# A change to a kernel

A Trainium2 kernel in raw Bass. Each change is traced through the code before it is run; then its result is given, and at the end why.

## The inputs

From the reference program:

~~~python
kernel_name = 'mk_macaron_d1_jaxref_r8_6ba0c9'
~~~

The reference program's inputs, by name, type and shape:

~~~text
L0_attn_x: float32 [8, 512, 128]
L0_attn_w_qkv: float32 [384, 128]
L0_attn_w_out: float32 [128, 128]
L0_ffn_cn_w1: float32 [128, 128]
L0_ffn_cn_b1: float32 [128]
L0_ffn_cn_w2: float32 [128, 64]
L0_ffn_cn_b2: float32 [64]
L0_ffn_cn_w3: float32 [64, 32]
L0_ffn_cn_b3: float32 [32]
L0_ffn_cn_w4: float32 [32, 1]
L0_ffn_cn_b4: float32 [1]
L0_ffn_gc_w1: float32 [128, 64]
L0_ffn_gc_b1: float32 [64]
L0_ffn_gc_w2: float32 [64, 32]
L0_ffn_gc_b2: float32 [32]
L0_ffn_gc_w3: float32 [32, 1]
L0_ffn_gc_b3: float32 [1]
L0_ffn_adaptive_range: float32 [1]
~~~

## The kernel

This version passes the check below. Parts that the changes do not touch are left out, as marked.

~~~python
from contextlib import ExitStack
import concourse.bass as bass
from concourse import mybir
P = 128
F32 = mybir.dt.float32
BF16 = mybir.dt.bfloat16
ALU = mybir.AluOpType
ACT = mybir.ActivationFunctionType
AX_X = mybir.AxisListType.X
EPS = 1e-5
BASE_COUPLING = 0.1
GF_SHARE, TF_SHARE = 0.7, 0.3
CYCLES = 3
Q_PARTS = [0, 0, 0, 1, 1, 2]
K_PARTS = [0, 1, 2, 0, 1, 0]
TERMS = len(Q_PARTS)
def macaron_kernel(nc, x, w_qkv, w_out, cn, gc, adaptive_range, cos_t, sin_t, ident_t, out):
    B, S, D = x.shape
    H, DH = 16, D // 16
    T = S // P
    HP = H // 2
    HALF = H // 2
    PAIRS = HALF // 2
    G = B // 4
    HEAD_ROWS = TERMS * DH
    MAX_ROW = 2 * HEAD_ROWS
    ROWS = MAX_ROW + 6
    SCALE = float(DH) ** -0.5
    VC = 32
    (w1, b1, w2, b2, w3, b3, w4, b4), (g1, gb1, g2, gb2, g3, gb3) = cn, gc
    with ExitStack() as ctx:
        def sb(name, shape, dt=F32):
            return ctx.enter_context(nc.sbuf_tensor(name, shape, dt))
        def sem(name):
            return ctx.enter_context(nc.semaphore(name))
        ps = ctx.enter_context(nc.psum_tensor("ps", [P, 8, 512], F32))
        xs = sb("xs", [P, B, T, D])
# ... lines 38 to 44 left out
        b1s, b2s, b3s, b4s = sb("b1s", [P, 1]), sb("b2s", [P, 1]), sb("b3s", [P, 1]), sb("b4s", [P, 1])
# ... lines 46 to 66 left out
        first_parts = big[:, 1, :].bitcast(BF16).rearrange("p (k a s) -> p k a s", k=2, a=4)
# ... lines 68 to 71 left out
        parts = sb("parts", [P, 2, 3, S], BF16)
        qst = sb("qst", [ROWS, 2, HP, S], BF16)
        kst = sb("kst", [ROWS, 2, HP, 2, S], BF16)
        orow = sb("orow", [3, S], BF16)
        vst = sb("vst", [P, 2, T, H, VC])
        nmax = sb("nmax", [P, 2, T, 2, PAIRS])
        nres = sb("nres", [P, T, 2, PAIRS])
        nparts = sb("nparts", [P, T, 2, 3, PAIRS], BF16)
        mrow = sb("mrow", [6 * PAIRS, S], BF16)
        rden = sb("rden", [P, T, H])
        S_ = {}
        for name in (
            "ident_in half_ready ln_var x_in0 x_in1 x_in2 x_in3 w_in w1_in cst_in wc_in st_out setup_dve setup_pool ones_dma ident_ready halves "
            "wT_ready wT_copied ln_stats ln_mv ln_rstd ln_out x_new first_q "
            "xn_ready xT_ready xnT_done q_ready q_done k_ready k_done v_ready v_done swapped rope_a rope_b "
            "rope_c part1 res1 part2 parts_ready fill0 fill1 st_ready st_used s_ready s_used "
            "exp_done pv_ready pv_used pv_step n1 nr1 n2 n3 maxT_ready maxT_done mrow_out0 mrow_out1 "
            "oT_ready oT_rden oT_used on_done onT_ready onT_done proj_ready proj_done kept0 kept1"
        ).split():
            S_[name] = sem(name)
        for g in range(G):
            for name in "T_ready T_copied L1_ready h1_done L2_ready h2_done L3_ready h3_done L4_ready th_done cs0 cs1 cs_ready mul_done upd_dve mul_pool upd_pool gh1_ready gh1_done gh2_ready gh2_done gth_ready gth_done s0_ready half_added".split():
                S_[name, g] = sem(f"{name}_{g}")
        def s(name, g=None):
            return S_[name] if g is None else S_[name, g]
        x_dram = x.rearrange("b (t p) d -> p b t d", p=P)
        out_dram = out.rearrange("b (t p) d -> p b t d", p=P)
        col = lambda v: v.rearrange("(p a) -> p a", a=1)
        def waits_for(eng, semaphore, count):
            if not isinstance(count, int) or count > 0:
                eng.wait_ge(semaphore, count)
        block = ctx.enter_context(nc.Block())
        WC_DMAS = 21
        SWAP_ROWS = PAIRS * DH // 2
        SWAPPED = [(r + SWAP_ROWS) % (2 * SWAP_ROWS) for r in range(2 * SWAP_ROWS)]
        LEAD = H - 4
        LN_CALLS = B // 2
        FILL = 16 * 2 * 2 * TERMS
        def pipeline(eng, iteration):
            for i in (-1, 0, 1):
                iteration(i, i % 2, i, i)
            with eng.Fori(1, B // 2 - 1) as j:
                for q in range(2):
                    iteration(2 * j + q, q, 2, B - 3)
            iteration(B - 2, (B - 2) % 2, B - 2, B - 2)
        def ahead(i, q, u):
            return (i, q, u + LEAD) if u < H - LEAD else (i + 1, 1 - q, u - (H - LEAD))
        def maxima_on(first, last, u):
            return (first >= 0 and last <= B - 1) if u < H - LEAD else (first >= -1 and last <= B - 2)
        def output_T(g, q):
            return oT0[:] if g == 0 and q else oT[:, g]
        def global_out(g, step):
            return ps[:, (g + step) % 2, 0:4]
# ... lines 125 to 128 left out
        def _(sp):
# ... lines 130 to 132 left out
            load_x(0)
            sp.dma_start(ident[:], ident_t).then_inc(s("ident_in"), 16)
            sp.dma_start(w1s[:], w1).then_inc(s("w1_in"), 16)
            sp.dma_start(b1s[:], col(b1)).then_inc(s("w1_in"), 16)
            load_x(1)
            sp.wait_ge(s("setup_dve"), 1)
            jobs = [(w2s[:], w2), (g1s[:], g1), (g2s[:], g2), (g3s[:], g3),
                    (gb1s[:], col(gb1)), (gb2s[:], col(gb2)),
                    (b4s[:], b4.partition_broadcast(P)), (gb3s[:], gb3.partition_broadcast(P)),
                    (ar[:], adaptive_range.partition_broadcast(P))]
            jobs += [(b2s[64 * i:64 * i + 64], col(b2)) for i in range(2)]
            jobs += [(b3s[32 * i:32 * i + 32], col(b3)) for i in range(4)]
            jobs += [(w3s[64 * i:64 * i + 64, 32 * i:32 * i + 32], w3) for i in range(2)]
            jobs += [(w4s[32 * i:32 * i + 32, i:i + 1], w4) for i in range(4)]
            assert len(jobs) == WC_DMAS
            for dst, src in jobs:
                sp.dma_start(dst, src).then_inc(s("wc_in"), 16)
            load_x(2)
            load_x(3)
            sp.dma_start(wnat[:, 3], w_out).then_inc(s("w_in"), 16)
            for j in range(2):
                src = w_qkv[j * D:(j + 1) * D].rearrange("(f hp par d) c -> par f d hp c", f=2, par=2, d=DH)
                for par in range(2):
                    for f in range(2):
                        r = 64 * par + 32 * f
                        sp.dma_start(wnat[r:r + 32, j], src[par, f]).then_inc(s("w_in"), 16)
            sp.dma_start(wnat[:, 2], w_qkv[2 * D:3 * D]).then_inc(s("w_in"), 16)
            sp.dma_start(cosb[:], cos_t).then_inc(s("cst_in"), 16)
            sp.dma_start(sinb[:], sin_t).then_inc(s("cst_in"), 16)
            sp.wait_ge(s("setup_pool"), 1)
            for q in range(2):
                for par in range(2):
                    r = MAX_ROW + 3 * par
                    sp.dma_start(kst[r:r + 3, q, :, par, :], orow[:].unsqueeze(1).to_broadcast([3, HP, S]))\
                        .then_inc(s("ones_dma"), 16)
            def stack_part(q, half, k, part, source=parts):
                pairs = slice(PAIRS * half, PAIRS * (half + 1))
                for par in range(2):
                    for t in range(TERMS):
                        if (Q_PARTS, K_PARTS)[k][t] == part:
                            r = HEAD_ROWS * par + t * DH
                            p0 = 64 * par + PAIRS * DH * half
                            dst = kst[r:r + DH, q, pairs, par, :] if k else qst[r:r + DH, q, pairs, :]
                            sp.dma_start(dst, source[p0:p0 + PAIRS * DH, k, part, :]).then_inc(s(f"fill{half}"), 16)
            def fill(b, q, half):
                if half == 0:
                    sp.wait_ge(s("parts_ready"), 2 * b + 1)
                if not isinstance(b, int) or b >= 2:
                    stack_free(b, half)
                for k in range(2):
                    for part in range(3):
                        stack_part(q, half, k, part)
            def stack_free(b, half):
                sp.wait_ge(s("st_ready"), T * (H * (b - 2) + HALF * (half + 1)))
            def iteration(i, q, first, last):
                if first >= 0 and last <= B - 2:
                    fill(i + 1, 1 - q, 1)
                if first >= 0 and last <= B - 3:
                    fill(i + 2, q, 0)
            for part, done in enumerate((4, 6, 7)):
                sp.wait_ge(s("first_q"), done)
                stack_part(0, 0, 0, part, first_parts)
            for part, done in enumerate(("part1", "part2", "parts_ready")):
                sp.wait_ge(s(done), 1)
                stack_part(0, 0, 1, part)
            for k in (1, 0):
                for part in range(3):
                    stack_part(0, 1, k, part, parts if k else first_parts)
            fill(1, 1, 0)
            pipeline(sp, iteration)
            for b in range(B):
                sp.wait_ge(s("x_new"), B + b + 1)
                sp.dma_start(out_dram[:, b], xs[:, b]).then_inc(s("st_out"), 16)
            sp.wait_ge(s("st_out"), 16 * B)
        @block.gpsimd
        def _(pool):
            nc.gpsimd.memset(minus_half[:], -0.5).then_inc(s("half_ready"), 1)
            def multiply(it, g):
                pool.wait_ge(s("cs_ready", g), it + 1)
                b, k = 4 * g + 3, slice(3 * T, 4 * T)
                for a in range(2):
                    last = nc.gpsimd.tensor_tensor(
                        tmp[:, g, 3, :, 64 * a:64 * a + 64].rearrange("p t (u d) -> p t u d", u=2),
                        st[:, b, :, 64 - 64 * a:128 - 64 * a].rearrange("p t (u d) -> p t u d", u=2),
                        coupling(g, k, a), ALU.mult)
                last.then_inc(s("mul_pool", g), 1)
            def update(it, g):
                multiply(it, g)
                pool.wait_ge(s("mul_pool", g), it + 1)
                nc.gpsimd.tensor_tensor(st[:, 4 * g + 3], st[:, 4 * g + 3], tmp[:, g, 3], ALU.add)\
                    .then_inc(s("upd_pool", g), 1)
            def invert(call, slots):
                pool.wait_ge(s("ln_var"), call + 1)
                nc.gpsimd.tensor_tensor(rstd[:, slots], var[:, slots], minus_half[:, slots], ALU.pow)\
                    .then_inc(s("ln_rstd"), 1)
            def cycles(n):
                with pool.Fori(0, CYCLES - 1) as c:
                    for g in range(G):
                        update(CYCLES * n + c, g)
            def rope_and_split(b, k):
                n = 2 * b + k - 1
                pool.wait_ge(s("q_done" if k == 0 else "k_done"), b + 1)
                nc.gpsimd.tensor_tensor(ra[:], qkf[:, k], cosb[:], ALU.mult).then_inc(s("rope_a"), 1)
                pool.wait_ge(s("swapped"), n + 2)
                nc.gpsimd.tensor_tensor(rb[:], qksw[:, k], sinb[:], ALU.mult).then_inc(s("rope_b"), 1)
                pool.wait_ge(s("rope_a"), n + 1)
                pool.wait_ge(s("rope_b"), n + 1)
                nc.gpsimd.tensor_tensor(rc[:], ra[:], rb[:], ALU.add).then_inc(s("rope_c"), 1)
                if not (k == 0 and isinstance(b, int) and b == 1):
                    for half in range(2):
                        waits_for(pool, s(f"fill{half}"), FILL * b)
                nc.gpsimd.tensor_tensor(parts[:, k, 0], ra[:], rb[:], ALU.add).then_inc(s("part1"), 1)
                pool.wait_ge(s("rope_c"), n + 1)
                pool.wait_ge(s("part1"), n + 1)
                nc.gpsimd.tensor_tensor(rd[:], rc[:], parts[:, k, 0], ALU.subtract).then_inc(s("res1"), 1)
                nc.gpsimd.tensor_tensor(parts[:, k, 1], rc[:], parts[:, k, 0], ALU.subtract).then_inc(s("part2"), 1)
                pool.wait_ge(s("res1"), n + 1)
                pool.wait_ge(s("part2"), n + 1)
                nc.gpsimd.tensor_tensor(parts[:, k, 2], rd[:], parts[:, k, 1], ALU.subtract)\
                    .then_inc(s("parts_ready"), 1)
            def iteration(i, q, first, last):
                if first >= 0 and last <= B - 3:
                    invert(LN_CALLS + i + 2, slice(q, q + 1))
                    rope_and_split(i + 2, 0)
                    rope_and_split(i + 2, 1)
            pool.wait_ge(s("half_ready"), 1)
            for pair in range(LN_CALLS):
                invert(pair, slice(2 * pair, 2 * pair + 2))
            nc.gpsimd.memset(orow[:], 1.0)
            nc.gpsimd.memset(kst[:].rearrange("p q h e c -> p (q h e c)").bitcast(F32), 0.0)\
                .then_inc(s("setup_pool"), 1)
            cycles(0)
            multiply(CYCLES - 1, 0)
            invert(LN_CALLS, slice(0, 1))
            pool.wait_ge(s("cst_in"), 32)
            pool.wait_ge(s("mul_done", 0), 3 * CYCLES)
            rope_and_split(0, 1)
            invert(LN_CALLS + 1, slice(1, 2))
            multiply(CYCLES - 1, 1)
            rope_and_split(1, 0)
            rope_and_split(1, 1)
            pipeline(pool, iteration)
            for pair in range(LN_CALLS):
                invert(LN_CALLS + B + pair, slice(2 * pair, 2 * pair + 2))
            cycles(1)
            for g in range(G):
                multiply(2 * CYCLES - 1, g)
        @block.vector
        def _(dve):
            nc.vector.memset(w3s[:], 0.0)
            nc.vector.memset(w4s[:], 0.0).then_inc(s("setup_dve"), 1)
            nc.vector.memset(vst[:].rearrange("p q t h c -> p (q t h c)"), 0.0).then_inc(s("setup_dve"), 1)
            dve.wait_ge(s("setup_dve"), 2)
            nc.vector.memset(vst[:].rearrange("p q t h c -> p (q t h) c")[:, :, DH:DH + 1], 1.0)\
                .then_inc(s("setup_dve"), 1)
            def token_stats(call, batches, slots):
                for src, k in zip(batches, range(slots.start, slots.stop)):
                    for t in range(T):
                        last = nc.vector.bn_stats(stats[:, k, t], src[:, t])
                last.then_inc(s("ln_stats"), 1)
            def token_variance(call, slots):
                for k in range(slots.start, slots.stop):
                    for t in range(T):
                        last = nc.vector.bn_aggr(mv[:, k, t], stats[:, k, t])
                last.then_inc(s("ln_mv"), 1)
                dve.wait_ge(s("ln_mv"), call + 1)
                nc.vector.tensor_scalar(var[:, slots], mv[:, slots, :, 1], EPS, None, ALU.add)\
                    .then_inc(s("ln_var"), 1)
            def normalise_tokens(src, dst, slot, ready):
                for t in range(T):
                    last = nc.vector.tensor_scalar(dst[:, t], src[:, t], mv[:, slot, t, 0:1], rstd[:, slot, t:t + 1],
                                                   ALU.subtract, ALU.mult)
                last.then_inc(ready, 1)
            def pair_variance(n, pair):
                call, slots = (LN_CALLS + B) * n + pair, slice(2 * pair, 2 * pair + 2)
                if n == 0:
# ... lines 309 to 312 left out
            def pair_normalise(n, pair):
                dve.wait_ge(s("ln_rstd"), (LN_CALLS + B) * n + pair + 1)
                for b in (2 * pair, 2 * pair + 1):
                    normalise_tokens(xs[:, b], st[:, b], b, s("ln_out"))
# ... lines 317 to 322 left out
                nc.vector.tensor_copy(g3r[:], g3s[:].to_broadcast([32, P])).then_inc(s("halves"), 1)
# ... lines 324 to 334 left out
            def multiply(g, k):
                for a in range(2):
                    last = nc.vector.tensor_tensor(
                        tmp[:, g, k, :, 64 * a:64 * a + 64].rearrange("p t (u d) -> p t u d", u=2),
                        st[:, 4 * g + k, :, 64 - 64 * a:128 - 64 * a].rearrange("p t (u d) -> p t u d", u=2),
                        coupling(g, slice(T * k, T * k + T), a), ALU.mult)
                last.then_inc(s("mul_done", g), 1)
# ... lines 342 to 360 left out
            def finish(n, g, k):
                if k < 3:
                    dve.wait_ge(s("mul_done", g), 3 * (CYCLES * (n + 1) - 1) + k + 1)
                else:
                    dve.wait_ge(s("mul_pool", g), CYCLES * (n + 1))
                dve.wait_ge(s("half_added", g), 4 * n + k + 1)
                add_half(tmp[:, g, k], 4 * g + k).then_inc(s("x_new"), 1)
            def cycles(n):
                for c in range(CYCLES - 1):
                    for g in range(G):
                        if c == 0:
                            dve.wait_ge(s("gth_done", g), n + 1)
                            nc.vector.tensor_scalar(s0[:, 4 * g:4 * g + 4], gth[:, 4 * g:4 * g + 4], ar_gf[:],
                                                    BASE_COUPLING, ALU.mult, ALU.add).then_inc(s("s0_ready", g), 1)
                            dve.wait_ge(s("s0_ready", g), n + 1)
                        update(CYCLES * n + c, g)
                        if c == CYCLES - 2:
                            add_state(n, g)
            def row_max(i, q, u, c):
                b, _, h = ahead(i, q, u)
                dve.wait_ge(s("s_ready"), 2 * (b * H + h) + c + 1)
                half, hl = h // HALF, h % HALF
                nc.vector.tensor_reduce(nmax[:, half, 2 * c:2 * c + 2, hl % 2, hl // 2:hl // 2 + 1],
                                        ps[:, 2 + 2 * c:4 + 2 * c, :], AX_X, ALU.max, negate=True)\
                    .then_inc(s("s_used"), 1)
            def split_max(b, half):
                n = 2 * b + half
                dve.wait_ge(s("s_used"), 2 * (b * H + (half + 1) * HALF))
                waits_for(dve, s("maxT_ready"), n)
                m = nmax[:, half]
                nc.vector.tensor_copy(nparts[:, :, :, 0], m).then_inc(s("n1"), 1)
# ... lines 392 to 408 left out
            def residual(i):
                dve.wait_ge(s("proj_ready"), i)
                nc.vector.tensor_tensor(batch_of(xs, i - 1), ps[:, 7, :], batch_of(xs, i - 1), ALU.add)\
                    .then_inc(s("proj_done"), 1)
# ... lines 413 to 416 left out
            def swap(b, k):
                nc.vector.stream_shuffle(qksw[:, k], qkf[:, k], SWAPPED).then_inc(s("swapped"), 1)
            def iteration(i, q, first, last):
                a_on = first >= 0 and last <= B - 3
                b = i + 2
                tokens = batch_of(xs, b).rearrange("p (t d) -> p t d", t=T) if a_on else None
                for u in range(H):
                    s_on = maxima_on(first, last, u)
                    if a_on and u == 0:
                        token_stats(LN_CALLS + b, [tokens], slice(q, q + 1))
                    if a_on and u == 1:
                        dve.wait_ge(s("ln_stats"), LN_CALLS + b + 1)
                    if s_on:
                        row_max(i, q, u, 0)
                    if a_on and u == 1:
                        token_variance(LN_CALLS + b, slice(q, q + 1))
                    if first >= 1 and 8 <= u < 8 + T:
                        normalise(i, u - 8)
                    if u == H - LEAD and first >= 0 and last <= B - 1:
                        split_max(i, 1)
                    if u == H - LEAD + HALF and first >= -1 and last <= B - 2:
                        split_max(i + 1, 0)
                    if first >= 1 and u == 13:
                        residual(i)
                    if a_on and u in (5, 6):
                        dve.wait_ge(s("qk"[u - 5] + "_done"), b + 1)
                    if s_on:
                        row_max(i, q, u, 1)
                    if a_on and u == 1:
                        dve.wait_ge(s("ln_rstd"), LN_CALLS + b + 1)
                        waits_for(dve, s("xT_ready"), b - 1)
                        normalise_tokens(tokens, xn[:, q], q, s("xn_ready"))
                    if a_on and u in (5, 6):
                        swap(b, u - 5)
                    if first >= B - 1 and last <= B - 1 and u == H - LEAD + 1:
                        next_tokens()
            def next_tokens():
                dve.wait_ge(s("proj_done"), B - 2)
                for pair in range(LN_CALLS - 1):
                    pair_variance(1, pair)
                for pair in range(LN_CALLS // 2):
                    pair_normalise(1, pair)
            def first_norm(b):
                dve.wait_ge(s("x_new"), b + 1)
                token_stats(LN_CALLS + b, [xs[:, b]], slice(b, b + 1))
                dve.wait_ge(s("ln_stats"), LN_CALLS + b + 1)
                token_variance(LN_CALLS + b, slice(b, b + 1))
            def first_normalise(b):
                dve.wait_ge(s("ln_rstd"), LN_CALLS + b + 1)
                normalise_tokens(xs[:, b], xn[:, b], b, s("xn_ready"))
            def rope_and_split_first_q():
                fa, fb, fc, fd = (xT[:, 0, j] for j in range(4))
                dve.wait_ge(s("cst_in"), 32)
                dve.wait_ge(s("q_done"), 1)
                swap(0, 0)
                nc.vector.tensor_tensor(fa, qkf[:, 0], cosb[:], ALU.mult).then_inc(s("first_q"), 1)
                dve.wait_ge(s("k_done"), 1)
                swap(0, 1)
                dve.wait_ge(s("swapped"), 1)
                nc.vector.tensor_tensor(fb, qksw[:, 0], sinb[:], ALU.mult).then_inc(s("first_q"), 1)
                dve.wait_ge(s("first_q"), 2)
                nc.vector.tensor_tensor(fc, fa, fb, ALU.add).then_inc(s("first_q"), 1)
                nc.vector.tensor_tensor(first_parts[:, 0, 0], fa, fb, ALU.add).then_inc(s("first_q"), 1)
                dve.wait_ge(s("first_q"), 4)
                nc.vector.tensor_tensor(fd, fc, first_parts[:, 0, 0], ALU.subtract).then_inc(s("first_q"), 1)
                nc.vector.tensor_tensor(first_parts[:, 0, 1], fc, first_parts[:, 0, 0], ALU.subtract).then_inc(s("first_q"), 1)
                dve.wait_ge(s("first_q"), 6)
                nc.vector.tensor_tensor(first_parts[:, 0, 2], fd, first_parts[:, 0, 1], ALU.subtract).then_inc(s("first_q"), 1)
# ... lines 485 to 491 left out
            for pair in range(LN_CALLS // 2, LN_CALLS):
                pair_normalise(0, pair)
            nc.vector.tensor_copy(ident_bf[:], ident[:]).then_inc(s("ident_ready"), 1)
            dve.wait_ge(s("halves"), 1)
            cycles(0)
            couple(CYCLES - 1, 0)
            multiply(0, 0)
            finish(0, 0, 0)
            first_norm(0)
            multiply(0, 1)
            first_normalise(0)
            multiply(0, 2)
            for k in range(1, 4):
                finish(0, 0, k)
            rope_and_split_first_q()
            first_norm(1)
            first_normalise(1)
            couple(CYCLES - 1, 1)
            for k in range(3):
                multiply(1, k)
            for k in range(4):
                finish(0, 1, k)
            for k in range(2):
                dve.wait_ge(s("qk"[k] + "_done"), 2)
                swap(1, k)
            dve.wait_ge(s("x_new"), B)
            pipeline(dve, iteration)
            iteration(B - 1, 1, B - 1, B - 1)
            iteration(B, 0, B, B)
            pair_normalise(1, LN_CALLS - 2)
            dve.wait_ge(s("proj_done"), B)
            pair_variance(1, LN_CALLS - 1)
            pair_normalise(1, LN_CALLS - 1)
            cycles(1)
            for g in range(G):
                couple(2 * CYCLES - 1, g)
                for k in range(3):
                    multiply(g, k)
# ... lines 530 to 532 left out
        def _(act):
            def evacuate(dst, src):
                return nc.scalar.activation(dst, src, ACT.Copy)
            def turned(it, g, first=False):
# ... lines 537 to 551 left out
            def gelu3(it, g):
                act.wait_ge(s("L3_ready", g), it + 1)
                nc.scalar.activation(h3[:, g], ps[:, 4 * g + 2, :], ACT.Gelu, bias=b3s[:]).then_inc(s("h3_done", g), 1)
            def tanh(it, g):
                act.wait_ge(s("L4_ready", g), it + 1)
                nc.scalar.activation(th[:, g].rearrange("p b t -> p t b"),
                                     ps[:, 4 * g + 3, 0:4 * T].rearrange("p (t b) -> p t b", b=4),
                                     ACT.Tanh, bias=b4h[:], scale=0.5).then_inc(s("th_done", g), 1)
# ... lines 560 to 596 left out
            def feed_forward(n):
                first_cycle(n)
                with act.Fori(1, CYCLES) as c:
                    it = CYCLES * n + c
                    for g in range(G):
                        turned(it, g)
                        gelu3(it - (g == 0), 1 - g)
                        tanh(it - (g == 0), 1 - g)
                        gelu1(it, g, range(4))
                        gelu2(it, g)
                gelu3(CYCLES * n + CYCLES - 1, 1)
                tanh(CYCLES * n + CYCLES - 1, 1)
            def exps(i, u, tiles):
                for mt in tiles:
                    act.wait_ge(s("st_ready"), (i * H + u) * T + mt + 1)
                    if mt == 0 and u % 4 == 0:
                        waits_for(act, s("pv_ready"), 4 * i + u // 4 - 1)
                    nc.scalar.activation(probs[:, u % 8, S * mt:S * (mt + 1)], ps[:, mt % 2, :],
                                         ACT.Exp, scale=SCALE).then_inc(s("exp_done"), 1)
            def take_pv(i, q, u):
# ... lines 617 to 619 left out
                act.wait_ge(s("pv_ready"), 4 * b + g + 1)
                waits_for(act, s("oT_ready"), T * (b - (g == 0)))
                evacuate(output_T(g, (q if b is i else 1 - q)), ps[:, 6, :]).then_inc(s("pv_used"), 1)
            def take_side_work(i, q, u, first, last):
                if first >= 0 and last <= B - 3:
# ... lines 625 to 643 left out
            def iteration(i, q, first, last):
                for u in range(H):
                    if first >= 0 and last <= B - 1:
                        exps(i, u, (0, 1))
                    if u > 0:
                        take_side_work(i, q, u - 1, first, last)
                    if first >= 0 and last <= B - 1:
                        exps(i, u, (2, 3))
                    if u == 6 and first >= 0 and last <= B - 1:
                        max_rows(i, q, 1)
                    if u == 14 and first >= -1 and last <= B - 2:
                        max_rows(i + 1, 1 - q, 0)
                    if u % 4 == 3:
                        if (u > 3 and first >= 0 and last <= B - 1) or (u == 3 and first >= 1):
                            take_pv(i, q, u + 1)
            def take_onT(i):
                act.wait_ge(s("onT_ready"), i)
                waits_for(act, s("proj_ready"), i - 1)
                evacuate(onT[:], ps[:, 7, :]).then_inc(s("onT_done"), 1)
            def take_max(b, half):
                n = 2 * b + half
                act.wait_ge(s("maxT_ready"), n + 1)
                waits_for(act, s(f"mrow_out{1 - half}"), 16 * (b + half))
                evacuate(mrow[:], ps[0:6 * PAIRS, 7, 0:S // 2].bitcast(BF16)).then_inc(s("maxT_done"), 1)
            def max_rows(b, q, half):
                act.wait_ge(s("maxT_done"), 2 * b + half + 1)
                act.dma_start(qst[MAX_ROW:ROWS, q, PAIRS * half:PAIRS * (half + 1), :], mrow[:])\
                    .then_inc(s(f"mrow_out{half}"), 16)
            feed_forward(0)
            act.wait_ge(s("wT_ready"), 1)
            evacuate(wT[:].rearrange("p a c -> p (a c)"), ps[:, 1, :]).then_inc(s("wT_copied"), 1)
            for b in range(2):
                act.wait_ge(s("xT_ready"), b + 1)
                evacuate(xnT[:, b], ps[:, 0, :]).then_inc(s("xnT_done"), 1)
                for k in range(2):
                    act.wait_ge(s("qk"[k] + "_ready"), b + 1)
                    if b == 1 and k == 0:
                        act.wait_ge(s("first_q"), 2)
                    if b == 1 and k == 1:
                        act.wait_ge(s("rope_b"), 1)
                    evacuate(qkf[:, k], ps[:, 1 - k, :]).then_inc(s("qk"[k] + "_done"), 1)
            pipeline(act, iteration)
            iteration(B - 1, 1, B - 1, B - 1)
            take_pv(B, 0, 4)
            feed_forward(1)
        @block.tensor
        def _(pe):
            def turn(it, n, g, k, first):
                if first:
                    pe.wait_ge(s("ln_out"), B * n + 4 * g + k + 1)
                elif k < 3:
                    pe.wait_ge(s("upd_dve", g), 3 * (it - n) - 2 + k)
                else:
                    pe.wait_ge(s("upd_pool", g), it - n)
                for t in range(T):
                    last = nc.tensor.transpose(ps[:, 4 * g + k, P * t:P * t + P], st[:, 4 * g + k, t], ident[:])
                last.then_inc(s("T_ready", g), 1)
            def layer1(it, g, ks):
                for k in ks:
                    pe.wait_ge(s("T_copied", g), 4 * it + k + 1)
                    nc.tensor.matmul(ps[:, 4 * g + k, :], w1s[:], xT[:, g, k], start=True, stop=True)\
                        .then_inc(s("L1_ready", g), 1)
# ... lines 706 to 712 left out
            def layer3(it, g):
                pe.wait_ge(s("h2_done", g), 2 * it + 2)
                for pr in range(2):
                    last = nc.tensor.matmul(ps[64 * pr:64 * pr + 64, 4 * g + 2, :], w3s[:], h2[:, g, pr],
                                            start=True, stop=True)
                last.then_inc(s("L3_ready", g), 1)
            def layer4(it, g):
                pe.wait_ge(s("h3_done", g), it + 1)
                for t in range(T):
                    last = nc.tensor.matmul(ps[:, 4 * g + 3, 4 * t:4 * t + 4], h3[:, g, P * t:P * t + P], w4s[:],
                                            start=True, stop=True)
                last.then_inc(s("L4_ready", g), 1)
# ... lines 725 to 740 left out
            def first_cycle(n):
# ... lines 742 to 752 left out
                if n == 0:
                    pe.wait_ge(s("wc_in"), 16 * WC_DMAS)
                layer2(it, 0, (0,))
                between(11)
# ... lines 757 to 760 left out
                global2(n, 0)
                layer4(it, 0)
                pe.wait_ge(s("halves"), 1)
                global3(n, 0)
                for k in range(4):
                    turn(it, n, 1, k, True)
                layer1(it, 1, (0, 1))
                global1(n, 1)
                layer1(it, 1, (2, 3))
                global2(n, 1)
                layer2(it, 1)
                global3(n, 1)
            def feed_forward(n):
                first_cycle(n)
                with pe.Fori(1, CYCLES) as c:
                    it = CYCLES * n + c
                    for g in range(G):
                        for k in range(4):
                            if g == 0 and k == 1:
                                pe.wait_ge(s("gth_done", 1), n + 1)
                            turn(it, n, g, k, False)
                        layer3(it - (g == 0), 1 - g)
                        layer1(it, g, (0,))
                        layer4(it - (g == 0), 1 - g)
                        layer1(it, g, (1, 2, 3))
                        layer2(it, g)
                layer3(CYCLES * n + CYCLES - 1, 1)
                layer4(CYCLES * n + CYCLES - 1, 1)
            def scores_T(i, q, u, mt):
                n = (i * H + u) * T + mt
                if u % HALF == 0 and mt == 0:
                    pe.wait_ge(s(f"mrow_out{u // HALF}"), 16 * i + 16)
                waits_for(pe, s("exp_done"), n - 1)
                nc.tensor.matmul(ps[:, mt % 2, :], kst[:, q, u // 2, u % 2, P * mt:P * mt + P],
                                 qst[:, q, u // 2, :], start=True, stop=True).then_inc(s("st_ready"), 1)
            def scores(i, q, u, lt):
                b, qb, h = ahead(i, q, u)
                if h % HALF == 0 and lt == 0:
                    pe.wait_ge(s(f"fill{h // HALF}"), FILL * (b + 1))
                if lt % 2 == 0:
                    waits_for(pe, s("s_used"), 2 * (b * H + h) + lt // 2 - 1)
                mm = nc.tensor.matmul(ps[:, 2 + lt, :], qst[0:MAX_ROW, qb, h // 2, P * lt:P * lt + P],
                                      kst[0:MAX_ROW, qb, h // 2, h % 2, :], start=True, stop=True)
                if lt % 2 == 1:
                    mm.then_inc(s("s_ready"), 1)
            def products(i, q, u):
                g = u // 4 - 1
                b, qb = (i, q) if g >= 0 else (i - 1, 1 - q)
                g, mt = g % 4, u % 4
                if mt == 0:
                    pe.wait_ge(s("exp_done"), (4 * b + g + 1) * 4 * T)
                    waits_for(pe, s("pv_used"), 4 * b + g)
                    if g == 0:
                        pe.wait_ge(s("v_done"), b + 1)
                for j in range(4):
                    h = 4 * g + j
                    last = nc.tensor.matmul(ps[32 * j:32 * j + 32, 6, :], vst[:, qb, mt, h, :],
                                            probs[:, h % 8, S * mt:S * mt + S], start=(mt == 0), stop=(mt == T - 1))
                if mt == T - 1:
                    last.then_inc(s("pv_ready"), 1)
# ... lines 821 to 884 left out
            def iteration(i, q, first, last):
                for u in range(H):
                    st_on = first >= 0 and last <= B - 1
                    s_on = maxima_on(first, last, u)
                    pv_on = (u >= 4 and st_on) or (u < 4 and first >= 1)
                    for t in (0, 1):
                        if st_on:
                            scores_T(i, q, u, t)
                        if s_on:
                            scores(i, q, u, t)
                    if pv_on:
                        products(i, q, u)
                    for t in (2, 3):
                        if st_on:
                            scores_T(i, q, u, t)
                        if s_on:
                            scores(i, q, u, t)
                    side_work(i, q, u, first, last)
            pe.wait_ge(s("ident_in"), 16)
            feed_forward(0)
            pe.wait_ge(s("w_in"), 16 * 10)
            for j in range(4):
                last = nc.tensor.transpose(ps[:, 1, P * j:P * j + P], wnat[:, j], ident[:])
            last.then_inc(s("wT_ready"), 1)
            for b in range(2):
                pe.wait_ge(s("xn_ready"), b + 1)
                waits_for(pe, s("k_done"), b)
                for t in range(T):
                    last = nc.tensor.transpose(ps[:, 0, P * t:P * t + P], xn[:, b, t], ident[:])
                last.then_inc(s("xT_ready"), 1)
                pe.wait_ge(s("xnT_done"), b + 1)
                if b == 0:
                    pe.wait_ge(s("wT_copied"), 1)
                waits_for(pe, s("q_done"), b)
                for k in range(2):
                    nc.tensor.matmul(ps[:, 1 - k, :], wT[:, k], xnT[:, b], start=True, stop=True)\
                        .then_inc(s("qk"[k] + "_ready"), 1)
            pe.wait_ge(s("th_done", 1), CYCLES)
            pe.wait_ge(s("ident_ready"), 1)
            pe.wait_ge(s("setup_dve"), 3)
            pe.wait_ge(s("ones_dma"), 16 * 4)
            pipeline(pe, iteration)
            iteration(B - 1, 1, B - 1, B - 1)
            for u in range(T):
                products(B, 0, u)
            feed_forward(1)
_INS = ['L0_attn_x', 'L0_attn_w_qkv', 'L0_attn_w_out',
        'L0_ffn_cn_w1', 'L0_ffn_cn_b1', 'L0_ffn_cn_w2', 'L0_ffn_cn_b2',
        'L0_ffn_cn_w3', 'L0_ffn_cn_b3', 'L0_ffn_cn_w4', 'L0_ffn_cn_b4',
        'L0_ffn_gc_w1', 'L0_ffn_gc_b1', 'L0_ffn_gc_w2', 'L0_ffn_gc_b2', 'L0_ffn_gc_w3', 'L0_ffn_gc_b3',
        'L0_ffn_adaptive_range']
def shape_constants(S, D, H):
    import numpy as np
    dh = D // H
    half = dh // 2
# ... lines 940 to 942 left out
    cos = np.tile(np.repeat(np.concatenate([cos, cos]), H // 4, axis=0), (4, 1))
    sin = np.tile(np.repeat(np.concatenate([-sin, sin]), H // 4, axis=0), (4, 1))
    return (np.ascontiguousarray(cos), np.ascontiguousarray(sin), np.eye(128, dtype=np.float32))
def kernel(**inputs):
# ... lines 947 to 952 left out
    def give(name, a):
        arrays[name] = a
        return nc.dram_tensor(name, a.shape, _mybir.dt.from_np(a.dtype), kind="ExternalInput").ap()
    for name in _INS:
        args.append(give(f"in_{name}_dram", _np.ascontiguousarray(inputs[name])))
    B, S, D = inputs['L0_attn_x'].shape
    tables = [give(f"in_{n}_dram", a) for n, a in zip(("cos", "sin", "ident"), shape_constants(S, D, 16))]
    out = nc.dram_tensor("out_0_dram", (B, S, D), _mybir.dt.float32, kind="ExternalOutput").ap()
# ... lines 961 to 964 left out
~~~

## The check

Each version is built for the chip and then run in the instruction-level simulator with its race detector on. The run must end, and the outputs must be finite and agree with the reference within bounds. A version can fail by a data race, a semaphore race, a deadlock, NaN or inf, wrong values, a read of memory that it has not written, or a refusal by the build. The simulator fills memory that was never written with NaN and refuses most reads of bytes that still belong to an earlier tile.

## Change 1, to the kernel above

~~~diff
--- before.py
+++ after.py
@@ -81,10 +81,10 @@
         rden = sb("rden", [P, T, H])
         S_ = {}
         for name in (
-            "ident_in half_ready ln_var x_in0 x_in1 x_in2 x_in3 w_in w1_in cst_in wc_in st_out setup_dve setup_pool ones_dma ident_ready halves "
+            "ident_in half_ready ln_var x_in0 x_in1 x_in2 x_in3 w_in w1_in cst_in wc_in st_out setup_dve setup_pool vst_zero vst_one ones_dma ident_ready halves "
             "wT_ready wT_copied ln_stats ln_mv ln_rstd ln_out x_new first_q "
             "xn_ready xT_ready xnT_done q_ready q_done k_ready k_done v_ready v_done swapped rope_a rope_b "
-            "rope_c part1 res1 part2 parts_ready fill0 fill1 st_ready st_used s_ready s_used "
+            "rope_c part1 res1 part2 parts_ready fill_even fill0 fill1 st_ready st_used s_ready s_used "
             "exp_done pv_ready pv_used pv_step n1 nr1 n2 n3 maxT_ready maxT_done mrow_out0 mrow_out1 "
             "oT_ready oT_rden oT_used on_done onT_ready onT_done proj_ready proj_done kept0 kept1"
         ).split():
@@ -101,7 +101,7 @@
             if not isinstance(count, int) or count > 0:
                 eng.wait_ge(semaphore, count)
         block = ctx.enter_context(nc.Block())
-        WC_DMAS = 21
+        WC_DMAS = 17
         SWAP_ROWS = PAIRS * DH // 2
         SWAPPED = [(r + SWAP_ROWS) % (2 * SWAP_ROWS) for r in range(2 * SWAP_ROWS)]
         LEAD = H - 4
@@ -115,7 +115,12 @@
                     iteration(2 * j + q, q, 2, B - 3)
             iteration(B - 2, (B - 2) % 2, B - 2, B - 2)
         def ahead(i, q, u):
-            return (i, q, u + LEAD) if u < H - LEAD else (i + 1, 1 - q, u - (H - LEAD))
+            b, q, h = (i, q, u + LEAD) if u < H - LEAD else (i + 1, 1 - q, u - (H - LEAD))
+            return b, q, b * H + h, (2 * h % HALF + h // PAIRS if even_first(i, h) else h)
+        def even_first(i, h):
+            return isinstance(i, int) and i == -1 and h < HALF
+        def filled(half, batches):
+            return FILL * batches - (FILL // 2 if half == 0 else 0)
         def maxima_on(first, last, u):
             return (first >= 0 and last <= B - 1) if u < H - LEAD else (first >= -1 and last <= B - 2)
         def output_T(g, q):
@@ -140,8 +145,7 @@
                     (gb1s[:], col(gb1)), (gb2s[:], col(gb2)),
                     (b4s[:], b4.partition_broadcast(P)), (gb3s[:], gb3.partition_broadcast(P)),
                     (ar[:], adaptive_range.partition_broadcast(P))]
-            jobs += [(b2s[64 * i:64 * i + 64], col(b2)) for i in range(2)]
-            jobs += [(b3s[32 * i:32 * i + 32], col(b3)) for i in range(4)]
+            jobs += [(b2s[:], b2.unsqueeze(0).to_broadcast([2, 64])), (b3s[:], b3.unsqueeze(0).to_broadcast([4, 32]))]
             jobs += [(w3s[64 * i:64 * i + 64, 32 * i:32 * i + 32], w3) for i in range(2)]
             jobs += [(w4s[32 * i:32 * i + 32, i:i + 1], w4) for i in range(4)]
             assert len(jobs) == WC_DMAS
@@ -165,15 +169,16 @@
                     r = MAX_ROW + 3 * par
                     sp.dma_start(kst[r:r + 3, q, :, par, :], orow[:].unsqueeze(1).to_broadcast([3, HP, S]))\
                         .then_inc(s("ones_dma"), 16)
-            def stack_part(q, half, k, part, source=parts):
+            def stack_part(q, half, k, part, source=parts, pars=(0, 1), count=None):
                 pairs = slice(PAIRS * half, PAIRS * (half + 1))
-                for par in range(2):
+                for par in pars:
                     for t in range(TERMS):
                         if (Q_PARTS, K_PARTS)[k][t] == part:
                             r = HEAD_ROWS * par + t * DH
                             p0 = 64 * par + PAIRS * DH * half
                             dst = kst[r:r + DH, q, pairs, par, :] if k else qst[r:r + DH, q, pairs, :]
-                            sp.dma_start(dst, source[p0:p0 + PAIRS * DH, k, part, :]).then_inc(s(f"fill{half}"), 16)
+                            sp.dma_start(dst, source[p0:p0 + PAIRS * DH, k, part, :])\
+                                .then_inc(count or s(f"fill{half}"), 16)
             def fill(b, q, half):
                 if half == 0:
                     sp.wait_ge(s("parts_ready"), 2 * b + 1)
@@ -191,13 +196,14 @@
                     fill(i + 2, q, 0)
             for part, done in enumerate((4, 6, 7)):
                 sp.wait_ge(s("first_q"), done)
-                stack_part(0, 0, 0, part, first_parts)
+                stack_part(0, 0, 0, part, first_parts, (0,), s("fill_even"))
             for part, done in enumerate(("part1", "part2", "parts_ready")):
                 sp.wait_ge(s(done), 1)
-                stack_part(0, 0, 1, part)
-            for k in (1, 0):
-                for part in range(3):
-                    stack_part(0, 1, k, part, parts if k else first_parts)
+                stack_part(0, 0, 1, part, parts, (0,), s("fill_even"))
+            for half, pars in ((0, (1,)), (1, (0, 1))):
+                for k in (1, 0):
+                    for part in range(3):
+                        stack_part(0, half, k, part, parts if k else first_parts, pars)
             fill(1, 1, 0)
             pipeline(sp, iteration)
             for b in range(B):
@@ -238,9 +244,9 @@
                 pool.wait_ge(s("rope_a"), n + 1)
                 pool.wait_ge(s("rope_b"), n + 1)
                 nc.gpsimd.tensor_tensor(rc[:], ra[:], rb[:], ALU.add).then_inc(s("rope_c"), 1)
-                if not (k == 0 and isinstance(b, int) and b == 1):
+                if not (isinstance(b, int) and 2 * b + k <= 2):
                     for half in range(2):
-                        waits_for(pool, s(f"fill{half}"), FILL * b)
+                        pool.wait_ge(s(f"fill{half}"), filled(half, b))
                 nc.gpsimd.tensor_tensor(parts[:, k, 0], ra[:], rb[:], ALU.add).then_inc(s("part1"), 1)
                 pool.wait_ge(s("rope_c"), n + 1)
                 pool.wait_ge(s("part1"), n + 1)
@@ -258,17 +264,21 @@
             pool.wait_ge(s("half_ready"), 1)
             for pair in range(LN_CALLS):
                 invert(pair, slice(2 * pair, 2 * pair + 2))
+            nc.gpsimd.memset(vst[:].rearrange("p q t h c -> p (q t h c)"), 0.0).then_inc(s("vst_zero"), 1)
+            pool.wait_ge(s("vst_zero"), 1)
+            nc.gpsimd.memset(vst[:].rearrange("p q t h c -> p (q t h) c")[:, :, DH:DH + 1], 1.0)\
+                .then_inc(s("vst_one"), 1)
             nc.gpsimd.memset(orow[:], 1.0)
             nc.gpsimd.memset(kst[:].rearrange("p q h e c -> p (q h e c)").bitcast(F32), 0.0)\
                 .then_inc(s("setup_pool"), 1)
             cycles(0)
             multiply(CYCLES - 1, 0)
-            invert(LN_CALLS, slice(0, 1))
+            for b in range(2):
+                invert(LN_CALLS + b, slice(b, b + 1))
+            multiply(CYCLES - 1, 1)
             pool.wait_ge(s("cst_in"), 32)
             pool.wait_ge(s("mul_done", 0), 3 * CYCLES)
             rope_and_split(0, 1)
-            invert(LN_CALLS + 1, slice(1, 2))
-            multiply(CYCLES - 1, 1)
             rope_and_split(1, 0)
             rope_and_split(1, 1)
             pipeline(pool, iteration)
@@ -281,15 +291,12 @@
         def _(dve):
             nc.vector.memset(w3s[:], 0.0)
             nc.vector.memset(w4s[:], 0.0).then_inc(s("setup_dve"), 1)
-            nc.vector.memset(vst[:].rearrange("p q t h c -> p (q t h c)"), 0.0).then_inc(s("setup_dve"), 1)
-            dve.wait_ge(s("setup_dve"), 2)
-            nc.vector.memset(vst[:].rearrange("p q t h c -> p (q t h) c")[:, :, DH:DH + 1], 1.0)\
-                .then_inc(s("setup_dve"), 1)
             def token_stats(call, batches, slots):
                 for src, k in zip(batches, range(slots.start, slots.stop)):
                     for t in range(T):
                         last = nc.vector.bn_stats(stats[:, k, t], src[:, t])
-                last.then_inc(s("ln_stats"), 1)
+                if call is not None:
+                    last.then_inc(s("ln_stats"), 1)
             def token_variance(call, slots):
                 for k in range(slots.start, slots.stop):
                     for t in range(T):
@@ -377,8 +384,8 @@
                         if c == CYCLES - 2:
                             add_state(n, g)
             def row_max(i, q, u, c):
-                b, _, h = ahead(i, q, u)
-                dve.wait_ge(s("s_ready"), 2 * (b * H + h) + c + 1)
+                _, _, n, h = ahead(i, q, u)
+                dve.wait_ge(s("s_ready"), 2 * n + c + 1)
                 half, hl = h // HALF, h % HALF
                 nc.vector.tensor_reduce(nmax[:, half, 2 * c:2 * c + 2, hl % 2, hl // 2:hl // 2 + 1],
                                         ps[:, 2 + 2 * c:4 + 2 * c, :], AX_X, ALU.max, negate=True)\
@@ -438,7 +445,7 @@
                         split_max(i + 1, 0)
                     if first >= 1 and u == 13:
                         residual(i)
-                    if a_on and u in (5, 6):
+                    if (a_on or first == -1) and u in (5, 6):
                         dve.wait_ge(s("qk"[u - 5] + "_done"), b + 1)
                     if s_on:
                         row_max(i, q, u, 1)
@@ -446,7 +453,7 @@
                         dve.wait_ge(s("ln_rstd"), LN_CALLS + b + 1)
                         waits_for(dve, s("xT_ready"), b - 1)
                         normalise_tokens(tokens, xn[:, q], q, s("xn_ready"))
-                    if a_on and u in (5, 6):
+                    if (a_on or first == -1) and u in (5, 6):
                         swap(b, u - 5)
                     if first >= B - 1 and last <= B - 1 and u == H - LEAD + 1:
                         next_tokens()
@@ -503,24 +510,26 @@
             multiply(0, 2)
             for k in range(1, 4):
                 finish(0, 0, k)
-            rope_and_split_first_q()
             first_norm(1)
-            first_normalise(1)
             couple(CYCLES - 1, 1)
             for k in range(3):
                 multiply(1, k)
+            rope_and_split_first_q()
+            first_normalise(1)
             for k in range(4):
                 finish(0, 1, k)
-            for k in range(2):
-                dve.wait_ge(s("qk"[k] + "_done"), 2)
-                swap(1, k)
             dve.wait_ge(s("x_new"), B)
             pipeline(dve, iteration)
             iteration(B - 1, 1, B - 1, B - 1)
+            dve.wait_ge(s("proj_done"), B - 1)
+            token_stats(None, [xs[:, B - 2]], slice(B - 2, B - 1))
             iteration(B, 0, B, B)
             pair_normalise(1, LN_CALLS - 2)
             dve.wait_ge(s("proj_done"), B)
-            pair_variance(1, LN_CALLS - 1)
+            last_call = 2 * LN_CALLS + B - 1
+            token_stats(last_call, [xs[:, B - 1]], slice(B - 1, B))
+            dve.wait_ge(s("ln_stats"), last_call + 1)
+            token_variance(last_call, slice(B - 2, B))
             pair_normalise(1, LN_CALLS - 1)
             cycles(1)
             for g in range(G):
@@ -604,8 +613,6 @@
                         tanh(it - (g == 0), 1 - g)
                         gelu1(it, g, range(4))
                         gelu2(it, g)
-                gelu3(CYCLES * n + CYCLES - 1, 1)
-                tanh(CYCLES * n + CYCLES - 1, 1)
             def exps(i, u, tiles):
                 for mt in tiles:
                     act.wait_ge(s("st_ready"), (i * H + u) * T + mt + 1)
@@ -672,9 +679,12 @@
             feed_forward(0)
             act.wait_ge(s("wT_ready"), 1)
             evacuate(wT[:].rearrange("p a c -> p (a c)"), ps[:, 1, :]).then_inc(s("wT_copied"), 1)
+            gelu3(CYCLES - 1, 1)
             for b in range(2):
                 act.wait_ge(s("xT_ready"), b + 1)
                 evacuate(xnT[:, b], ps[:, 0, :]).then_inc(s("xnT_done"), 1)
+                if b == 0:
+                    tanh(CYCLES - 1, 1)
                 for k in range(2):
                     act.wait_ge(s("qk"[k] + "_ready"), b + 1)
                     if b == 1 and k == 0:
@@ -686,6 +696,8 @@
             iteration(B - 1, 1, B - 1, B - 1)
             take_pv(B, 0, 4)
             feed_forward(1)
+            gelu3(2 * CYCLES - 1, 1)
+            tanh(2 * CYCLES - 1, 1)
         @block.tensor
         def _(pe):
             def turn(it, n, g, k, first):
@@ -764,7 +776,9 @@
                 global3(n, 0)
                 for k in range(4):
                     turn(it, n, 1, k, True)
-                layer1(it, 1, (0, 1))
+                    if k == 1:
+                        layer1(it, 1, (0,))
+                layer1(it, 1, (1,))
                 global1(n, 1)
                 layer1(it, 1, (2, 3))
                 global2(n, 1)
@@ -784,8 +798,6 @@
                         layer4(it - (g == 0), 1 - g)
                         layer1(it, g, (1, 2, 3))
                         layer2(it, g)
-                layer3(CYCLES * n + CYCLES - 1, 1)
-                layer4(CYCLES * n + CYCLES - 1, 1)
             def scores_T(i, q, u, mt):
                 n = (i * H + u) * T + mt
                 if u % HALF == 0 and mt == 0:
@@ -794,11 +806,13 @@
                 nc.tensor.matmul(ps[:, mt % 2, :], kst[:, q, u // 2, u % 2, P * mt:P * mt + P],
                                  qst[:, q, u // 2, :], start=True, stop=True).then_inc(s("st_ready"), 1)
             def scores(i, q, u, lt):
-                b, qb, h = ahead(i, q, u)
-                if h % HALF == 0 and lt == 0:
-                    pe.wait_ge(s(f"fill{h // HALF}"), FILL * (b + 1))
+                b, qb, n, h = ahead(i, q, u)
+                if even_first(i, h) and h == 0 and lt == 0:
+                    pe.wait_ge(s("fill_even"), FILL // 2)
+                elif lt == 0 and (h == 1 if even_first(i, h) else h % HALF == 0):
+                    pe.wait_ge(s(f"fill{h // HALF}"), filled(h // HALF, b + 1))
                 if lt % 2 == 0:
-                    waits_for(pe, s("s_used"), 2 * (b * H + h) + lt // 2 - 1)
+                    waits_for(pe, s("s_used"), 2 * n + lt // 2 - 1)
                 mm = nc.tensor.matmul(ps[:, 2 + lt, :], qst[0:MAX_ROW, qb, h // 2, P * lt:P * lt + P],
                                       kst[0:MAX_ROW, qb, h // 2, h % 2, :], start=True, stop=True)
                 if lt % 2 == 1:
@@ -906,28 +920,32 @@
             for j in range(4):
                 last = nc.tensor.transpose(ps[:, 1, P * j:P * j + P], wnat[:, j], ident[:])
             last.then_inc(s("wT_ready"), 1)
+            layer3(CYCLES - 1, 1)
             for b in range(2):
                 pe.wait_ge(s("xn_ready"), b + 1)
                 waits_for(pe, s("k_done"), b)
                 for t in range(T):
                     last = nc.tensor.transpose(ps[:, 0, P * t:P * t + P], xn[:, b, t], ident[:])
                 last.then_inc(s("xT_ready"), 1)
+                if b == 0:
+                    layer4(CYCLES - 1, 1)
+                    pe.wait_ge(s("wT_copied"), 1)
                 pe.wait_ge(s("xnT_done"), b + 1)
-                if b == 0:
-                    pe.wait_ge(s("wT_copied"), 1)
                 waits_for(pe, s("q_done"), b)
                 for k in range(2):
                     nc.tensor.matmul(ps[:, 1 - k, :], wT[:, k], xnT[:, b], start=True, stop=True)\
                         .then_inc(s("qk"[k] + "_ready"), 1)
             pe.wait_ge(s("th_done", 1), CYCLES)
             pe.wait_ge(s("ident_ready"), 1)
-            pe.wait_ge(s("setup_dve"), 3)
+            pe.wait_ge(s("vst_one"), 1)
             pe.wait_ge(s("ones_dma"), 16 * 4)
             pipeline(pe, iteration)
             iteration(B - 1, 1, B - 1, B - 1)
             for u in range(T):
                 products(B, 0, u)
             feed_forward(1)
+            layer3(2 * CYCLES - 1, 1)
+            layer4(2 * CYCLES - 1, 1)
 _INS = ['L0_attn_x', 'L0_attn_w_qkv', 'L0_attn_w_out',
         'L0_ffn_cn_w1', 'L0_ffn_cn_b1', 'L0_ffn_cn_w2', 'L0_ffn_cn_b2',
         'L0_ffn_cn_w3', 'L0_ffn_cn_b3', 'L0_ffn_cn_w4', 'L0_ffn_cn_b4',
~~~

### Trace

1. Hunks in order.
- Names: `vst_zero`, `vst_one`, `fill_even` added.
- `WC_DMAS` 21 to 17; `b2s`, `b3s` load by one DMA each.
- `ahead` returns four values; batch 0's first eight heads are reordered; `filled` discounts half a FILL for half 0.
- `stack_part` gains `pars`, `count`; batch 0's par 0, half 0 parts count on `fill_even`, par 1 on `fill0`.
- Pool: skip condition in `rope_and_split`; `vst` memsets; inverts and `multiply` reordered.
- DVE: `vst` memsets removed; `token_stats(None, ...)`; `row_max` index; batch 1 swaps moved into iteration -1; first-batch work reordered; last LN pair split.
- ACT and PE: last `layer3`/`layer4`/`gelu3`/`tanh` of group 1 deferred (banks 6, 7).
- PE: `layer1` split; `scores` waits changed; `vst_one` replaces `setup_dve` 3.

2. Loads. The jobs are 9 + 2 + 2 + 4 = 17, equal to `WC_DMAS`. `b2s[:]` is [128,1] against [2,64], both 128 elements in order i*64+j; `b3s` is the same with 4*32. Differing shapes of equal count already occur in `sp.dma_start(dst, source[p0:p0 + PAIRS * DH, k, part, :])` ([8,4,S] against [32,S]). The repeated source is a broadcast, which a DMA source may be. This closes.

3. Head order. D=128, H=16, DH=8, HALF=8, PAIRS=4, LEAD=12. At i=-1, u=4..11 gives h=0..7 before mapping; `2 * h % HALF + h // PAIRS` gives 0,2,4,6,1,3,5,7, a permutation. The returned `b * H + h` keeps the sequence number 0..7, so `s_ready` 2n+c+1 and `s_used` 2n+lt//2-1 count as before. u=12..15 gives heads 8..11. `split_max(0, 0)` waits `s_used` 16, after all eight. `nmax` is indexed by the mapped head. This closes.

4. Fill counts. TERMS=6, so FILL=16*24=384. Par 0 of half 0 has 12 DMAs, hence `fill_even`=192=FILL//2. Par 1 gives `fill0`=192=`filled(0,1)`; `fill1`=384. For batch 1, `fill0`=576=768-192. Can later DMAs meet batch 0's count? `fill(1, 1, 0)` waits `parts_ready` 3, which pool reaches only in `rope_and_split(1, 1)` after waiting for `fill0` 192 and `fill1` 384. No.

5. Does pool overwrite `parts[:, 1]` in `rope_and_split(1, 1)` while the `fill_even` DMAs still read it? Pool waits only for `fill0` and `fill1` there, and the Trainium skill says DMAs on one queue do not complete in order. However, pool also waits `s("swapped")` >= n+2=4. The fourth swap is now DVE's `swap(1, 1)` at i=-1, u=6, after `row_max` at u=4, whose `s_ready` 1 comes after PE's `pe.wait_ge(s("fill_even"), FILL // 2)`. The chain orders the write after all twelve DMAs. For n=1 the split writes `parts[:, 0]`, which batch 0 does not use (it uses `first_parts`). Closed by the swap's new place.

6. Does that new place deadlock? PE's first scores need `fill_even`: `first_q` 7 from DVE before the pipeline, and `parts_ready` 1 from pool's `rope_and_split(0, 1)`, which needs `swapped` 2, done in `rope_and_split_first_q`. DVE's u=5,6 waits need `q_done`, `k_done` 2, which need `xn_ready` 2 and `first_q` 2 and `rope_b` 1, all earlier. No cycle.

7. What does the first scores matmul read under the new, weaker wait? Writers, par 0: `r = HEAD_ROWS * par + t * DH`, so with par=0 the DMAs write rows 0..47 of `qst[r:r + DH, q, pairs, :]` and of `kst[..., par, :]` (HEAD_ROWS=48). Par 1 writes rows 48..95 and counts only on `fill0`. The reader, unchanged, is `qst[0:MAX_ROW, qb, h // 2, P * lt:P * lt + P]` with MAX_ROW=96, against `kst[0:MAX_ROW, qb, h // 2, h % 2, :]`.
So head 0 contracts over all 96 rows. On the `kst` side rows 48..95 of plane 0 are the zeros of the pool memset, already ordered through SP and `ones_dma`. On the `qst` side rows 48..95 hold the odd heads' q, which `stack_part(0, half, k, part, parts if k else first_parts, pars)` with half 0, pars (1,), k=0 writes, issued after the even DMAs.

8. Is there another wait that orders those writes before PE? For heads 0, 2, 4, 6 the first branch waits only `fill_even` 192 at h=0; the `fill0` wait needs h==1, the fifth head (u=8). The PE waits just before the pipeline are `th_done`, `ident_ready`, `vst_one`, `ones_dma` 64, none incremented by these DMAs. `mrow_out0` and `scores_T` are not active at i=-1 (`st_on` needs first >= 0). `side_work` is partly unseen, but the printed scores wait and matmul stand on their own. SP does not wait for PE between the even and odd stacks either. Thus PE reads qst rows 48..95, pairs 0..3, q=0, while up to six SP DMAs write them with no order in either direction. The earlier wait for the full 384 covered them.

9. Value effect. No printed line writes these `qst` rows earlier: the printed memset is for `kst` only. If the DMA has not landed, NaN times a zero weight would be NaN in bank 2. The unordered overlap exists on every schedule, whether or not the bytes have landed.

10. `vst`. Pool zeroes, waits `vst_zero`, then writes column DH; PE waits `vst_one` 1 before the pipeline, so later v work follows. SBUF memset is legal on pool. SP's `setup_dve` 1 still comes from the `w4s` memset. Closes.

11. Deferred group 1 work. PE's w transposes into bank 1 follow `layer3(2, 0)` in the loop, which waits `h2_done` of group 0 at 6. ACT's `gelu3(2, 1)` awaits `L3_ready`, issued by PE just after the transposes. `tanh(2, 1)` follows `xnT_done` 1, and PE issues `layer4` before waiting for `xnT_done`. DVE reaches `first_normalise(0)` with group 0's results only, so `couple(2, 1)` is fed. The pipeline still waits `th_done` 3, so banks 6 and 7 are free. Aliases inside `big` are in left-out lines.

12. Pool order: both inverts precede `multiply(2, 1)`. DVE's `first_norm(1)` precedes `couple(2, 1)`, so no cycle. Tail: `last_call`=15, equal to the former (4+8)+3. Batch 6 stats follow `proj_done` 7; the aggregate waits `ln_stats` 16, after both stats sets were issued. The `layer1` split keeps its `T_copied` waits.

13. Weighing. Counts, the swap chain and the deferred work close. The certain fault is step 8: even heads read the odd-head rows of `qst` under a semaphore covering only the even rows. NaN from unwritten rows is a possible companion, but the unordered DMA write against the PE read holds on all schedules. The forecast is a data race on `qst`.

Verdict before the run: it fails with a data race (chance of passing: 6 in 100).

### Result

The version read memory that it had not written, or went out of bounds.

~~~text
RuntimeError: Attempt to read data for sbuf tensor qst (id: 55) accessed memory that's partially uninitialized
~~~

## Trying a fix

Steps 7 to 9 found this fault: `qst` in the message is the operand `qst[0:MAX_ROW, ...]`, and the partially uninitialized part is rows 48 to 95, which `fill_even` 192 does not cover. A repair must limit the even heads' contraction to `HEAD_ROWS`.

~~~diff
--- before.py
+++ after.py
@@ -814,6 +814,7 @@
                 if lt % 2 == 0:
                     waits_for(pe, s("s_used"), 2 * n + lt // 2 - 1)
-                mm = nc.tensor.matmul(ps[:, 2 + lt, :], qst[0:MAX_ROW, qb, h // 2, P * lt:P * lt + P],
-                                      kst[0:MAX_ROW, qb, h // 2, h % 2, :], start=True, stop=True)
+                rows = HEAD_ROWS if even_first(i, h) and h % 2 == 0 else MAX_ROW
+                mm = nc.tensor.matmul(ps[:, 2 + lt, :], qst[0:rows, qb, h // 2, P * lt:P * lt + P],
+                                      kst[0:rows, qb, h // 2, h % 2, :], start=True, stop=True)
                 if lt % 2 == 1:
                     mm.then_inc(s("s_ready"), 1)
~~~

Heads 0, 2, 4 and 6 of batch 0 now read only rows 0 to 47, all counted by `fill_even`. The dropped rows met zeros of `kst`, so the sums stay the same. Odd heads still wait for `fill0` 192 at head 1. No count changes. The remaining risk is a second fault that the early stop hid, such as an alias in left-out lines. A pass is likely. Chance of passing: 80 in 100.

The patched version passed the check.

The run confirms that narrowing the read ends the failure; the patched version was not run on a chip. This cures the fault and gives up no overlap. The cause says a repair "must limit the even heads' contraction", but waiting for `fill0` 192 as well as `fill_even` 192 before head 0 would also serve, at the price of the early start. Only batch 0's even heads are narrowed. The rows come from the code; the message names none.

## Why change 1 failed

The deciding rule comes from the check: a version whose matmul reads memory it has not written fails, even where the other operand holds zeros. Before the change, head 0 waited until all of batch 0's first-half DMAs had been counted, so every row that the matmul read had landed.

On a chip (not run), finite stale bytes would contribute zero, while stale NaN or infinity would spoil the maxima. Harm therefore depends on leftover SBUF contents, which nothing printed settles.

The trace in hindsight. Steps 7 and 8 reached the right read, rows and missing wait. The choice of kind in step 13 was wrong, and step 9 expected NaN in bank 2 where the simulator stops at the read. Step 9 found that "No printed line writes these `qst` rows earlier", yet step 13 put the race first and left the unwritten rows as "a possible companion".

It was assumed that unordered access is reported before a read of missing bytes. The order of issue pointed the other way: the odd `qst` DMAs come after the twelve even DMAs and after six odd `kst` DMAs. At `fill_even` 192 probably none of them had been issued, and this is the first use of those rows, so the read itself fails. In the patched version the unordered pair is gone too, because batch 0's even heads no longer touch the rows in this matmul.

Step 11 is too narrow in saying that DVE reaches `first_normalise(0)` "with group 0's results only". DVE has first run `cycles(0)`, which updates both groups for two cycles. Those come from work that PE and ACT do in `first_cycle` and inside the loop, before the deferred part, so the closing stands.

To carry over. When a change splits one wait into an earlier wait for part of a buffer, compare the reader's full range with the bytes that part writes. If the rest has no earlier writer at all and its own writes may not yet have been issued, expect a matmul's read of unwritten memory rather than only a race, even where the other operand is zero there.
